# A change to a kernel

A Trainium2 kernel in raw Bass. Each change is traced through the code before it is run; then its result is given, and at the end why.

## The inputs

From the reference program:

~~~python
kernel_name = 'mk_seq_postln_d1_jaxref_r8_41af75'
~~~

The reference program's inputs, by name, type and shape:

~~~text
L0_attn_hidden_states: float32 [8, 512, 128]
L0_attn_W_in: float32 [512, 128]
L0_attn_conv_w: float32 [256, 4]
L0_attn_conv_b: float32 [256]
L0_attn_log_dt: float32 [256]
L0_attn_log_A_real: float32 [256, 8]
L0_attn_A_imag: float32 [256, 8]
L0_attn_C_re: float32 [256, 8]
L0_attn_C_im: float32 [256, 8]
L0_attn_D: float32 [256]
L0_attn_W_out: float32 [128, 256]
L0_ffn_gate_w: float32 [8, 128]
L0_ffn_gate_b: float32 [8]
L0_ffn_expert_bias: float32 [8]
L0_ffn_w1: float32 [8, 128, 512]
L0_ffn_b1: float32 [8, 512]
L0_ffn_w2: float32 [8, 512, 128]
L0_ffn_b2: float32 [8, 128]
~~~

## The kernel

This version passes the check below. Parts that the changes do not touch are left out, as marked.

~~~python
import math
from contextlib import ExitStack
import numpy as np
import concourse.bass as bass
from concourse import mybir
F32 = mybir.dt.float32
I32 = mybir.dt.int32
U32 = mybir.dt.uint32
ALU = mybir.AluOpType
ACT = mybir.ActivationFunctionType
AX = mybir.AxisListType
P = 128
BATCH, SEQ, DM = 8, 512, 128
CHAN, STATES, TAPS = 256, 8, 4
EXPERTS, DFF = 8, 512
TOKENS = BATCH * SEQ
CHUNK = P
CHUNKS = SEQ // CHUNK
TILES = TOKENS // P
PAIRS = TILES // 2
GH = 8
STRIPS, STRIP = 4, 32
PAIR = GH // STRIPS
GROUPS = CHAN // GH
LAGS = CHUNKS - 1
SCOLS = LAGS * BATCH
KLEN = CHUNK + 1
KROW = 2 * CHUNK
BLOCKS = TILES + EXPERTS - 1
REGION = TOKENS + P
EMPTY_ROW = EXPERTS // 2 * REGION
SLOT_ROWS = EMPTY_ROW + P
FILL_ROWS = 7
FILL_TURNS = SLOT_ROWS // P // FILL_ROWS
FILLS = (5, 5, 5, 4)
KINDS = EXPERTS + 1
MANY = 1000.0
PHASES = ((4, 8), (6, 16))
assert all(blocks <= 4 * quads - (EXPERTS - 1) and blocks % 4 == 0 for quads, blocks in PHASES)
QUADS = TILES // 4
SHORT_PAUSE, PAUSED_STORES = 128, 24
ROW = DM + 4
TOKEN_COL = DM
NO_TOKEN = 1 << 17
MAGNITUDE = 0x7fffffff
FCH = DFF // P
EPS = 1e-5
MAGIC = float(1.5 * 2 ** 23)
TWO_PI = 6.2831850
QUARTER = float(math.pi / 2)
TURN = float(1.0 / (2.0 * math.pi))
T_SLOTS = 8
LAG_ORDER = (3, 1, 2)
X_BANKS, Z_BANKS = (4, 5, 0, 1), (2, 3, 6, 7)
LEAD = 3
WARMING = 3
A_BATCH = 4
XPAD = TAPS - 1
FIRST = 2 * GH
EARLY = 14
UP_BANKS, SLOT_BANKS, DOWN_BANKS = (0, 1, 4, 5), (2, 3), (6, 7)
AHEAD = 2
HT_LEAD, F1_LEAD = 3, 2
ROWS_RING, OUT_RING, STAGE_RING, DEEP = 12, 12, 4, 4
PAIRED = BLOCKS - 5
assert PAIRED % 2 == 0 and PAIRED % DEEP == 2 and BLOCKS % DEEP == 3
X1_RING = 8
assert BLOCKS == 3 * ROWS_RING + 3
def wait_past(engine, semaphore, count):
    if not isinstance(count, int) or count > 0:
        engine.wait_ge(semaphore, count)
def wait_apart(engine, semaphore, count):
    if not isinstance(count, int) or count > 0:
        engine.wait_ge(semaphore, count)
        engine.nop(nofuse=True)
def build(nc, hidden_t, w_in_t, conv_w, conv_b, states, d_skip, w_out, gate_w_t,
          gate_b, expert_bias, w1, b1, w2, b2, out):
    kext = nc.dram_tensor("kernel_rows", [CHAN, KROW], F32).ap()
    rows_dram = nc.dram_tensor("decay_and_turns", [2, P * GROUPS], F32).ap()
    toeplitz = bass.AP(kext.tensor, 0, [[1, P], [KROW, CHAN], [1, CHUNK]])
    slots_dram = nc.dram_tensor("dispatched_rows", [SLOT_ROWS, ROW], F32).ap()
    out_rows = out.rearrange("b l d -> (b l) d")
    ctx = ExitStack()
    with ctx:
        def sb(name, shape, dt=F32):
            return ctx.enter_context(nc.sbuf_tensor(name, shape, dt))
        def sem(name):
            return ctx.enter_context(nc.semaphore(name))
        banks = ctx.enter_context(nc.psum_tensor("banks", [P, 8 * 512], F32))
        bank = [banks[:, i * 512:(i + 1) * 512] for i in range(8)]
        def backwards(i, at, count):
            return bass.AP(banks[:, :].tensor, i * 512 + at, [[8 * 512, P], [CHUNK, count], [-1, CHUNK]])
        X = sb("X", [P, CHAN, TILES])
        Z = sb("Z", [P, CHAN, TILES])
        BR = sb("BR", [P, 3 * 4096])
        CR = sb("CR", [P, GROUPS * KLEN])
        TR = sb("TR", [P, T_SLOTS * GH * CHUNK])
        RE = sb("RE", [P, 4096 + 3840])
        RW, EN = RE[:, 0:4096], RE[:, 4096:]
# ... lines 100 to 108 left out
        XT = sb("XT", [P, A_BATCH, XPAD + SEQ])
# ... lines 110 to 112 left out
        BC = Wx[:, :, :].rearrange("p t c -> p (t c)").rearrange("p (k m c) -> p k m c", k=2, m=4)
        V = Win[:, 0:2 * GH * SCOLS].rearrange("p (k h c) -> p k h c", k=2, h=GH)
# ... lines 115 to 129 left out
        ident = sb("ident", [P, P])
        LATE = 2048 + 384
        before = Win[:, 2 * GH * SCOLS:]
# ... lines 133 to 138 left out
        XG = EN[:, 2816:3328].rearrange("p (k h t) -> p k h t", k=2, h=GH)
        YT = EN[:, 3328:3840].rearrange("p (k c) -> p k c", k=2)
        GT = RW[:, 0:2048].rearrange("p (s k c) -> p s k c", s=2, k=4)
# ... lines 142 to 150 left out
        LG = EN[:, 3712:3744].rearrange("p (k e) -> p k e", k=4)
        first = EN[:, 3744:3776].rearrange("p (k e) -> p k e", k=4)
        top = EN[:, 3776:3784].rearrange("p (i k) -> p i k", i=2)
        def late(at, shape, dt=F32):
            view = CR[:, LATE + 768 + at:LATE + 768 + at + shape]
            return view if dt == F32 else view.bitcast(dt)
# ... lines 157 to 165 left out
        bexp = late(176, BLOCKS + 1, I32)
# ... lines 167 to 170 left out
        OH = EN[:, 0:80].rearrange("p (s e k) -> p s e k", s=2, e=EXPERTS)
# ... lines 172 to 182 left out
        XS = rows_home[:, 0:ROWS_RING * ROW].rearrange("p (s c) -> p s c", s=ROWS_RING)
        F = rows_home[:, 2048:2048 + OUT_RING * DM].rearrange("p (s c) -> p s c", s=OUT_RING)
        stage_home = Z[:, :, :].rearrange("p t c -> p (t c)")
        WS = stage_home[:, 0:STAGE_RING * DFF].rearrange("p (s c) -> p s c", s=STAGE_RING)
        HT = stage_home[:, 2048:2048 + DEEP * DFF].rearrange("p (s c) -> p s c", s=DEEP)
        XsT = stage_home[:, 4096:4096 + DEEP * P].rearrange("p (s c) -> p s c", s=DEEP)
# ... lines 189 to 260 left out
        s_gt = sem("gated_t_copied")
# ... lines 262 to 279 left out
        s_be2 = sem("block_experts_ready")
# ... lines 281 to 285 left out
        s_oc = sem("one_hot_constants_ready")
        s_ew = sem("expert_weights_loaded")
        s_xs = [sem(f"slots_loaded{k}") for k in range(ROWS_RING)]
        s_ep = sem("slots_transposed")
        s_ext = sem("slots_t_copied")
        s_up = sem("hidden_summed")
        s_ws = [sem(f"first_weights_staged{k}") for k in range(STAGE_RING)]
# ... lines 293 to 301 left out
        s_f7 = sem("normalized_ready")
        s_out = [sem(f"out_stored{k}") for k in range(OUT_RING)]
        LOG_DT, LOG_A, A_IM, C_RE, C_IM = range(5)
        (DT, EA, AR, AI, TURNS, TH, EM1, ER, CM1, WR, WI, T1, T2, PP, QQ, AXX, AYY, MX, RAT, PHI, AMP, DEN, T3,
         T4) = range(24)
        def block_of(step, behind):
            n = step - behind
            return n if 0 <= n < BLOCKS else None
        def table_values(engine, which, n, last):
            return nc.values_load_multi_w_load_instructions(
                which[0:1, n:n + 4] if isinstance(n, int) else which[0:1, bass.ds(n, 4)], engines=[engine.engine], min_val=0, max_val=last,
                skip_runtime_bounds_check_because="the table is counted on the chip and clamped to its range")[1]
        def projected(slot, k):
            at = (k % 2) * (DM + EXPERTS)
            return bank[2 + slot * 2 + k // 2][:, at:at + DM + EXPERTS]
        def all_projected(slot, first_col, cols):
            pair = banks[:, (2 + slot * 2) * 512:(4 + slot * 2) * 512].rearrange("p (b c) -> p b c", b=2)
            return pair[:, :, 0:2 * (DM + EXPERTS)].rearrange("p b (k c) -> p b k c", k=2)[:, :, :, first_col:first_col + cols]
        def quad_of(step, behind):
            n = step - behind
            if not 0 <= n < QUADS:
                return None
            return n, n % 2, (n + A_BATCH) % BATCH
        def stage_weights(queue, n, e):
            wait_past(queue, s_up, n - (STAGE_RING - 1))
            queue.dma_start(WS[:, n % STAGE_RING, :], w1.rearrange("e d f -> (e d) f")[bass.ds(e * P, P), :])\
                 .then_inc(s_ws[n % STAGE_RING], 16)
        def load_batch(queue, b):
            slot = b % A_BATCH
            queue.dma_start(XT[:, slot, XPAD:], hidden_t[:, b, :]).then_inc(s_xt[slot], 16)
        block = ctx.enter_context(nc.Block(no_gpsimd_drain=True))
        @block.sync
        def _(sp):
            sp.dma_start(prm[:, :, :], states).then_inc(s_params, 16)
            sp.dma_start(cw_row[:, :], conv_w.rearrange("t c -> (t c)").unsqueeze(0)).then_inc(s_cw, 16)
            for b in range(2, A_BATCH):
                load_batch(sp, b)
# ... lines 339 to 366 left out
            def load_toeplitz(r, k):
                group = r * T_SLOTS + k
                if not isinstance(r, int):
                    sp.wait_ge(s_tm, group - (T_SLOTS - 1))
                sp.dma_start(Tring[:, k, :, :], toeplitz[:, bass.ds(group * GH, GH), :]).then_inc(s_t[k], 16)
# ... lines 372 to 379 left out
            sp.dma_start(B1, b1).then_inc(s_b1, 16)
            sp.dma_start(W2.rearrange("p e q -> p (e q)"), w2).then_inc(s_ew, 16)
            sp.dma_start(B2.rearrange("p e d -> p (e d)"), b2.to_broadcast([P, EXPERTS * DM])).then_inc(s_ew, 16)
            for n in range(QUADS - A_BATCH):
                sp.wait_ge(s_o, n * 4 + 4)
                load_batch(sp, n)
            last_row = EMPTY_ROW
            def load_slots(n, row):
                slot, turn = n % ROWS_RING, n // ROWS_RING
                if turn:
                    old = n - ROWS_RING
                    sp.wait_ge(s_out[old % OUT_RING], (old // OUT_RING + 1) * 16)
                sp.dma_start(XS[:, slot, :], slots_dram[bass.ds(row, P), :]).then_inc(s_xs[slot], 16)
            sp.wait_ge(s_be2, 1)
            experts = table_values(sp, bexp, 0, EXPERTS - 1)
            for n in range(STAGE_RING):
                stage_weights(sp, n, experts[n])
            sp.wait_ge(s_first, 1)
            rows = table_values(sp, first_row, 0, last_row)
            sp.wait_ge(s_tp, QUADS * 4)
            ends = [blocks for quads, blocks in PHASES]
            placed = [quads for quads, blocks in PHASES] + [QUADS]
# ... lines 402 to 405 left out
            for g in range(4, BLOCKS, 4):
                if g in ends:
                    phase = ends.index(g) + 1
                    sp.wait_ge(s_be2, phase + 1)
                    sp.wait_ge(s_first, phase + 1)
                    for n in range(placed[phase - 1], placed[phase]):
# ... lines 412 to 417 left out
            for k in range(OUT_RING):
                sp.wait_ge(s_out[k], 16 * ((BLOCKS - 1 - k) // OUT_RING + 1))
        @block.gpsimd
        def _(pool):
# ... lines 422 to 447 left out
            def group_tables(r, k):
                g = r * 2 + k
                wait_apart(pool, s_s, g - 1)
                one = bass.ds(g, 1)
                falls = decay.rearrange("p m (s n g) -> p (m s) n g", s=STRIPS, g=GROUPS)[:, :, :, one].rearrange("p m n g -> p m (n g)")
                nc.gpsimd.tensor_tensor(
                    BC[:, k, 0:LAGS, :].rearrange("p m (s r n) -> p (m s) r n", s=STRIPS, r=2),
                    Btab[:, :, :, :, :, one].rearrange("p m s r n g -> p (m s) r (n g)"),
                    falls.unsqueeze(2).to_broadcast([P, LAGS * STRIPS, 2, PAIR * STATES]), ALU.mult).then_inc(s_bc, 1)
# ... lines 457 to 459 left out
            def up_or_down(view, first_up, step_up, first_down, step_down):
                pairs = view.rearrange("p (q r) -> p r q", r=2)
                for r, at, step in ((0, first_up, step_up), (1, first_down, step_down)):
                    nc.gpsimd.iota(pairs[:, r, :], [[step, EXPERTS // 2]], base=at, channel_multiplier=0,
                                   allow_small_or_imprecise_dtypes=True)
# ... lines 465 to 485 left out
            def apart(columns):
                pauses[0] += 1
                nc.gpsimd.memset(pause[:, 0:columns], 0.0).then_inc(s_pause, 1)
                pool.wait_ge(s_pause, pauses[0])
            def quad_ready(n):
                wait_apart(pool, s_pos, n + 1)
                wait_apart(pool, s_x1, n + 1)
            def dispatch(n, k):
                batch = (n + A_BATCH) % BATCH
                pool.indirect_dma_start(slots_dram, bass.IndirectOffsetOnAxis(pos[:, batch, k:k + 1], 0),
                                        X1[:, batch, k, :], None).then_inc(s_sc[batch], 16)
            def store(n):
                slot = n % OUT_RING
                wait_apart(pool, s_f7, n + 1)
                if n < PAUSED_STORES:
                    apart(SHORT_PAUSE)
                pool.indirect_dma_start(
                    out_rows, bass.IndirectOffsetOnAxis(XS[:, n % ROWS_RING, TOKEN_COL:TOKEN_COL + 1].bitcast(U32), 0),
                    F[:, slot, :], None, bounds_check=TOKENS - 1, oob_is_err=False).then_inc(s_out[slot], 16)
            nc.gpsimd.memset(before, 0.0).then_inc(s_cconst, 1)
            pool.wait_ge(s_cconst, 1)
# ... lines 507 to 534 left out
        def _(act):
# ... lines 536 to 545 left out
            def c_decay(groups):
                for g in groups:
                    last = nc.scalar.activation(Ctab[:, g, :], jrow[:, :], ACT.Exp, scale=sm[:, AR, g:g + 1])
                last.then_inc(s_ce, 1)
# ... lines 550 to 554 left out
            def keep_z(i, k):
                n = i * 4 + k
                if n == PAIRS - 1:
                    act.wait_ge(s_zlast, 1)
                else:
                    act.wait_ge(s_a, n + 1)
                nc.scalar.activation(z_groups[:, k % 2, :, :, i * 2 + k // 2, :],
                                     bank[Z_BANKS[k]][:, :].rearrange("p (j g c) -> p j g c", j=2, c=GH), ACT.Copy)\
                  .then_inc(s_z, 1)
            def state_sines(i):
                for q, scale, bias in ((1, TWO_PI, 0.0), (0, -TWO_PI, quarter[:, :])):
                    rows = Btab[:, LAG_ORDER[i] - 1, :, q, :, :].rearrange("p s n g -> p s (n g)")
                    if i == 0:
                        act.wait_ge(s_bt, 2)
                    elif q:
                        act.wait_ge(s_bw, i * 4 + 4)
                        nc.scalar.activation(Btab[:, LAG_ORDER[i] - 1, :, 0, :, :].rearrange("p s n g -> p s (n g)"), rows, ACT.Abs)\
                          .then_inc(s_ba, 1)
                    else:
                        act.wait_ge(s_ba, i)
                    nc.scalar.activation(rows, rows, ACT.Sin, scale=scale, bias=bias).then_inc(s_bs, 1)
            def state_decay(lag):
                nc.scalar.activation(decay[:, lag, :], decay_row, ACT.Exp, scale=tau[:, lag:lag + 1]).then_inc(s_be, 1)
            def c_sines(half):
                part = turnsC[:, half * 16:half * 16 + 16, :].rearrange("p g j -> p (g j)")
                act.wait_ge(s_ct, half + 1)
                nc.scalar.activation(part, part, ACT.Sin, scale=TWO_PI).then_inc(s_cs, 1)
            def c_turns(half):
                act.wait_ge(s_phi, 1)
                for g in range(half * 16, half * 16 + 16):
                    last = nc.scalar.activation(turnsC[:, g, :], jrow[:, :], ACT.Identity, scale=sm[:, TURNS, g:g + 1],
                                                bias=sm[:, PHI, g:g + 1])
                last.then_inc(s_cl, 1)
# ... lines 588 to 615 left out
            nc.scalar.activation(ssq[:, 0, 0:1], epscol[:, :], ACT.Silu).then_inc(s_silu, 1)
            nc.scalar.activation(ssq[:, 1, 0:1], epscol[:, :], ACT.Copy).then_inc(s_cc, LEAD)
            keep_z(3, 2)
            def group_input(r, k):
                g = r * 2 + k
                wait_past(act, s_s, g - 1)
                nc.scalar.activation(XG[:, k, :, :], X[:, bass.ds(g * GH, GH), :], ACT.Silu).then_inc(s_xg, 1)
            def group_product(r, k):
                g = r * 2 + k
                wait_past(act, s_y, g)
                nc.scalar.activation(BC[:, k, LAGS, :], Ctab[:, bass.ds(g, 1), 1:KLEN].rearrange("p g j -> p (g j)"),
                                     ACT.Copy).then_inc(s_cc, 1)
                act.wait_ge(s_tm, g + 1)
                later_first = backwards(k, CHUNK - 1, 2)
                nc.scalar.activation(YT[:, k, :].rearrange("p (j u) -> p j u", j=2), later_first, ACT.Copy).then_inc(s_yt, 1)
            act.wait_ge(s_xfirst, 1)
            group_input(0, 0)
# ... lines 633 to 637 left out
            def gate_silu(r):
                part = Z[:, bass.ds(r * 2 * GH, 2 * GH), :].rearrange("p c t -> p (c t)")
                nc.scalar.activation(part, part, ACT.Silu).then_inc(s_zs, 1)
            def groups_and_gate(r):
                for k in range(2):
                    group_product(r, k)
                    group_input(r + 1, k)
                gate_silu(r + 1)
# ... lines 646 to 651 left out
            def copy_gated(s):
                at = quad_of(s, 0)
                if at:
                    n, slot, batch = at
                    wait_past(act, s_o, n * 4 - 4)
                    for j in range(2 if n else 1):
                        act.wait_ge(s_tp, n * 4 + (j * 2 + 2))
                        nc.scalar.activation(GT[:, slot, j * 2:j * 2 + 2, :].rearrange("p k c -> p (k c)"), bank[j],
                                             ACT.Copy).then_inc(s_gt, 1)
            def squares(s):
                at = quad_of(s, 1)
                if at:
                    n, slot, batch = at
                    wait_past(act, s_rs, n - 1)
                    for k in range(4):
                        act.wait_ge(s_o, n * 4 + (k // 2 * 2 + 2))
                        wait_past(act, s_sq, n * 4 + k)
                        nc.scalar.activation(square, projected(slot, k)[:, 0:DM], ACT.Square,
                                             accum_out=ssq[:, slot, k:k + 1]).then_inc(s_sq, 1)
            def deviation(s):
                at = quad_of(s, 1)
                if at:
                    n, slot, batch = at
                    act.wait_ge(s_sq, n * 4 + 4)
                    act.wait_ge(s_sqrt, 1)
                    nc.scalar.activation(sd[:, slot, :], ssq[:, slot, :], ACT.Sqrt, scale=1.0 / DM, bias=epscol[:, :])\
                      .then_inc(s_sd, 1)
            nc.scalar.activation(sd[:, 0, 0:1], epscol[:, :], ACT.Sqrt).then_inc(s_sqrt, 1)
            for s in range(QUADS + 1):
                if s not in (1, 2):
                    copy_gated(s)
                squares(s)
                deviation(s)
                if s in (1, 2):
                    copy_gated(s)
            def copy_slots(t, j):
                n = t * DEEP + j
                act.wait_ge(s_ep, n + 1)
                wait_past(act, s_up, n - (DEEP - 1))
                nc.scalar.activation(XsT[:, j % DEEP, :], bank[SLOT_BANKS[j % 2]][:, 0:P], ACT.Copy).then_inc(s_ext, 1)
            def expert_deviations(t, j, part):
                act.wait_ge(s_f4, t * DEEP + (j + 1))
                nc.scalar.activation(esd[:, part], emv[:, part, 1], ACT.Sqrt, bias=epscol[:, :]).then_inc(s_f5, 1)
            def bias_and_relu(t, j, experts):
                n = t * DEEP + j
                act.wait_ge(s_up, n + 1)
                wait_past(act, s_dn, n - (DEEP - 1))
                for c in range(FCH):
                    last = nc.scalar.activation(HT[:, j, c * P:c * P + P], bank[UP_BANKS[j]][:, c * P:c * P + P],
                                                ACT.Relu, bias=B1[:, bass.ds(experts[j] * FCH + c, 1)])
                last.then_inc(s_ht, 1)
            def hidden_turn(t, deviations):
                experts = table_values(act, bexp, t * DEEP, EXPERTS - 1)
                for j in range(DEEP):
                    copy_slots(t, j + 1)
                    if j % 2 and deviations:
                        expert_deviations(t, j - DEEP, slice(j - 1, j + 1))
                    bias_and_relu(t, j, experts)
            act.wait_ge(s_be2, 1)
            nc.scalar.activation(HT[:, 0, 0:1], epscol[:, :], ACT.Copy).then_inc(s_ht, HT_LEAD)
            act.wait_ge(s_ht, HT_LEAD)
            act.wait_ge(s_b1, 16)
            copy_slots(0, 0)
            hidden_turn(0, False)
            hidden_turn(1, True)
            act.wait_ge(s_be2, 2)
            hidden_turn(2, True)
            hidden_turn(3, True)
            act.wait_ge(s_be2, 4)
            turns = BLOCKS // DEEP
            with act.Fori(4, turns) as t:
                hidden_turn(t, True)
            experts = table_values(act, bexp, turns * DEEP, EXPERTS - 1)
            copy_slots(turns, 1)
            bias_and_relu(turns, 0, experts)
            copy_slots(turns, 2)
            expert_deviations(turns, 1 - DEEP, slice(0, 2))
            bias_and_relu(turns, 1, experts)
            expert_deviations(turns, 2 - DEEP, slice(2, 3))
            bias_and_relu(turns, 2, experts)
            expert_deviations(turns, 3 - DEEP, slice(3, 4))
            for j in range(3):
                expert_deviations(turns, j, slice(j, j + 1))
        @block.vector
        def _(dve):
            steps = [0]
            def done(instruction):
                steps[0] += 1
                instruction.then_inc(s_vstep, 1)
                dve.wait_ge(s_vstep, steps[0])
# ... lines 742 to 763 left out
            def bias(i, k):
                n = i * 4 + k
                dve.wait_ge(s_a, n + 1)
                b = bass.ds(i * 2 + k // 2, 1)
                tt(x_pairs[:, :, k % 2, :, b].rearrange("p c j b -> p j (c b)"),
                   bank[X_BANKS[k]][:, :].rearrange("p (j c) -> p j c", j=2),
                   cbias[:, :].unsqueeze(1).to_broadcast([P, 2, CHAN]), ALU.add).then_inc(s_xb, 1)
            def state_turns(i, step):
                lag = tau[:, LAG_ORDER[i] - 1:LAG_ORDER[i]]
                for half in range(2):
# ... lines 774 to 778 left out
                    if step == 0:
                        ts(cosine.bitcast(I32), row, lag, None, ALU.mult).then_inc(s_bw, 1)
                    elif step == 1:
                        stt(sine, row, lag, cosine.bitcast(I32), ALU.mult, ALU.subtract).then_inc(s_bw, 1)
                    else:
                        ts(cosine.bitcast(U32), sine.bitcast(U32), MAGNITUDE, None, ALU.bitwise_and).then_inc(s_bt, 1)
            dve.wait_ge(s_cb, 16)
            dve.wait_ge(s_const, 1)
# ... lines 787 to 818 left out
            done(tt(v(T1), v(RAT), v(RAT), ALU.mult))
            ts(v(T3), v(T1), 1.0, None, ALU.add).then_inc(s_rat, 1)
            dve.wait_ge(s_rat, 1)
            done(tt(v(T1), v(EA), v(EA), ALU.mult))
# ... lines 823 to 829 left out
            def reflect(condition, about):
                done(ts(v(T2), v(PHI), -2.0, about, ALU.mult, ALU.add))
                done(tt(v(T2), v(T2), v(T1), ALU.mult))
                done(tt(v(PHI), v(PHI), v(T2), ALU.add))
# ... lines 834 to 839 left out
            dve.wait_ge(s_const, 1)
            ts(v(PHI), v(PHI), phase[:, :], None, ALU.add).then_inc(s_phi, 1)
            dve.wait_ge(s_hyp, 1)
            done(tt(v(AMP), v(T4), v(DEN), ALU.mult))
# ... lines 844 to 847 left out
            def c_fraction(half):
                dve.wait_ge(s_cl, half + 1)
                wait_past(dve, s_ct, half)
                part, whole = turnsC[:, half * 16:half * 16 + 16, :], wholeC
                done(ts(whole, part, MAGIC, MAGIC, ALU.add, ALU.subtract))
                tt(part, part, whole, ALU.subtract).then_inc(s_ct, 1)
            def c_table(half):
                part = slice(half * 16, half * 16 + 16)
                dve.wait_ge(s_ce, 2)
                dve.wait_ge(s_cs, half + 1)
                tt(Ctab[:, part, :], Ctab[:, part, :], turnsC[:, part, :], ALU.mult).then_inc(s_c, 1)
# ... lines 859 to 898 left out
            def states(r, k):
                g = r * 2 + k
                dve.wait_ge(s_s, g + 1)
                wait_past(dve, s_y, g)
                shape = [P, STRIPS, PAIR, SCOLS]
                stt(V[:, k, :, :].rearrange("p (s h) c -> p s h c", s=STRIPS),
                    bank[6 + k][:, 0:PAIR * SCOLS].rearrange("p (h c) -> p h c", h=PAIR).unsqueeze(1).to_broadcast(shape),
                    sm[:, AMP, bass.ds(g, 1)],
                    mask8[:, :].rearrange("p (s h) -> p s h", s=STRIPS).unsqueeze(3).to_broadcast(shape), ALU.mult, ALU.mult)\
                    .then_inc(s_v, 1)
            def output(r, k):
                g = r * 2 + k
                group = X[:, bass.ds(g * GH, GH), :]
                gates = Z[:, bass.ds(g * GH, GH), :].rearrange("p h t -> p (h t)").rearrange("p (t h) -> p h t", h=GH)
                dve.wait_ge(s_zs, r + 1)
                dve.wait_ge(s_y, g + 2)
                tt(group, bank[4 + k][:, 0:GH * TILES].rearrange("p (h t) -> p h t", h=GH), gates, ALU.mult).then_inc(s_yc, 1)
            dve.wait_ge(s_a, PAIRS)
            dve.wait_ge(s_const, 3)
            dve.wait_ge(s_late, 64)
            ts(centre[:, 0:DM], ident[:, :], 1.0 / DM, None, ALU.subtract).then_inc(s_ctr, 1)
            tt(gbias[:, 2, :], gbias[:, 0, :], gbias[:, 1, :], ALU.add).then_inc(s_ctr, 1)
            states(0, 0)
# ... lines 922 to 928 left out
            dve.wait_ge(s_gwp, 1)
            nc.vector.tensor_copy(centre[:, DM:], bank[2][:, 0:EXPERTS]).then_inc(s_gw, 1)
            output(GROUPS // 2 - 1, 1)
            dve.wait_ge(s_wop, 1)
            nc.vector.tensor_copy(Wo.rearrange("p j c -> p (j c)"), bank[3][:, 0:2 * (DM + EXPERTS)])\
              .then_inc(s_wox, 1)
            def scale(s):
                at = quad_of(s, 1)
                if at:
                    n, slot, batch = at
                    dve.wait_ge(s_sd, n + 1)
                    nc.vector.reciprocal(rs[:, slot, :], sd[:, slot, :]).then_inc(s_rs, 1)
            def each_expert(a):
                return a.unsqueeze(2).to_broadcast([P, 4, EXPERTS])
            def hot(slot):
                return OH[:, slot, :, 0:4].rearrange("p e k -> p k e")
# ... lines 945 to 968 left out
            def normalize_quad(s):
                at = quad_of(s, 1)
                if at:
                    n, slot, batch = at
                    tt(X1[:, batch, :, 0:DM].rearrange("p (b k) c -> p b k c", b=2), all_projected(slot, 0, DM),
                       rs[:, slot, :].rearrange("p (b k) -> p b k", b=2).unsqueeze(3).to_broadcast([P, 2, 2, DM]),
                       ALU.mult).then_inc(s_x1, 1)
# ... lines 976 to 992 left out
            def kinds_of(at, end):
                count = end - at
                shape = [P, count, KINDS]
                return (count, lambda a: a.unsqueeze(1).to_broadcast(shape), brow[:, 0:count].unsqueeze(2).to_broadcast(shape),
                        passed[:, 0:count, :], begun[:, 0:count, :], block_rows[:, 0:count, :])
# ... lines 998 to 1013 left out
            def experts_of_blocks(at, end):
                count, each_kind, each_block, over, under, rows = kinds_of(at, end)
                tt(c(3), c(2), c(1), ALU.subtract)
                done(tt(over, each_kind(c(2)), each_block, ALU.is_le))
                tt(under, each_kind(c(3)), each_block, ALU.is_le)
                done(nc.vector.tensor_reduce(bexpf[:, 0:count], over, AX.X, ALU.add))
                ts(bexp[:, at:end], bexpf[:, 0:count], EXPERTS - 1.0, None, ALU.min).then_inc(s_be2, 2 if at == PHASES[-1][1] else 1)
                if at:
                    done(tt(c(4), c(3), c(5), ALU.subtract))
            def rows_of_kinds(at, end):
                count, each_kind, each_block, over, under, rows = kinds_of(at, end)
                tt(c(4), c(4) if at else c(3), back, ALU.mult)
                done(tt(under, under, over, ALU.subtract))
                done(tt(c(4), c(4), base, ALU.add))
            def rows_of_blocks(at, end):
                count, each_kind, each_block, over, under, rows = kinds_of(at, end)
                done(tt(rows, row_steps[:, 0:count, :], each_kind(c(4)), ALU.add))
                done(tt(rows, rows, under, ALU.mult))
                done(nc.vector.tensor_reduce(bstart[:, 0:count], rows, AX.X, ALU.add))
                nc.vector.tensor_copy(first_row[:, at:end], bstart[:, 0:count]).then_inc(s_first, 1)
                dve.wait_ge(s_first, 1 + sum(at >= blocks_then for quads_then, blocks_then in PHASES))
            dve.wait_ge(s_yc, GROUPS + LEAD)
# ... lines 1036 to 1042 left out
            dve.wait_ge(s_tp, 4)
            nc.vector.tensor_copy(GT[:, 0, 2:4, :].rearrange("p k c -> p (k c)"), bank[1]).then_inc(s_gt, 1)
            for s in range(QUADS + 2):
                if s != QUADS:
# ... lines 1047 to 1064 left out
            rows_of_blocks(PHASES[0][1], PHASES[1][1])
            dve.wait_ge(s_ew, 32)
            dve.wait_ge(s_be2, 1)
            def second_bias(n, e):
                slot = n % OUT_RING
                dve.wait_ge(s_ep, n + 1)
                wait_past(dve, s_out[slot], n // OUT_RING * 16)
                tt(F[:, slot, :], XS[:, n % ROWS_RING, 0:DM], B2[:, bass.ds(e, 1), :].rearrange("p e d -> p (e d)"), ALU.add)\
                  .then_inc(s_f2, 1)
            def residual(n):
                slot = n % OUT_RING
                dve.wait_ge(s_dn, n + 1)
                dve.wait_ge(s_f2, n + 1)
                tt(F[:, slot, :], bank[DOWN_BANKS[n % 2]][:, 0:P], F[:, slot, :], ALU.add).then_inc(s_f1, 1)
            def deviations_then(n):
                return n // 2 + 1 if n < PAIRED else PAIRED // 2 + n - PAIRED + 1
            def scales_of(n):
                part = slice(n % DEEP, n % DEEP + (2 if n < PAIRED else 1))
                dve.wait_ge(s_f5, deviations_then(n))
                nc.vector.reciprocal(ers[:, part], esd[:, part]).then_inc(s_f6, 1)
            def normalize(n):
                slot, deep = n % OUT_RING, n % DEEP
                dve.wait_ge(s_f6, deviations_then(n))
                ts(F[:, slot, :], F[:, slot, :], emv[:, deep, 0:1], ers[:, deep:deep + 1], ALU.subtract, ALU.mult)\
                  .then_inc(s_f7, 1)
            def moments(n):
                slot, deep = n % OUT_RING, n % DEEP
                dve.wait_ge(s_f1, n + (F1_LEAD + 1))
                nc.vector.bn_stats(est[:, deep, :], F[:, slot, :]).then_inc(s_f3, 1)
            def mean_and_variance(n):
                deep = n % DEEP
                wait_apart(dve, s_f3, n + 1)
                nc.vector.bn_aggr(emv[:, deep, :], est[:, deep, :]).then_inc(s_f4, 1)
            experts = table_values(dve, bexp, 0, EXPERTS - 1)
            second_bias(0, experts[0])
            for new in range(BLOCKS):
                residual(new)
                if new >= 2 and new % 2 == 0 and new <= PAIRED:
                    scales_of(new - 2)
                if 2 <= new < PAIRED + 2:
                    normalize(new - 2)
                moments(new)
                if new > PAIRED:
                    scales_of(new - 1)
                    mean_and_variance(new)
                    normalize(new - 1)
                else:
                    mean_and_variance(new)
                if new == 0:
                    blocks_by_expert(QUADS, PHASES[1][1])
                elif new == 1:
                    experts_of_blocks(PHASES[1][1], BLOCKS + 1)
                elif new == 2:
                    rows_of_kinds(PHASES[1][1], BLOCKS + 1)
                elif new == 3:
                    rows_of_blocks(PHASES[1][1], BLOCKS + 1)
                if new + 1 < BLOCKS:
                    if new % 4 == 3:
                        if new + 1 == PHASES[0][1]:
                            dve.wait_ge(s_be2, 2)
                        elif new + 1 == PHASES[1][1]:
                            dve.wait_ge(s_be2, 4)
                        experts = table_values(dve, bexp, new + 1, EXPERTS - 1)
                    second_bias(new + 1, experts[(new + 1) % 4])
            scales_of(BLOCKS - 1)
            normalize(BLOCKS - 1)
        @block.tensor
        def _(pe):
            mm = nc.tensor.matmul
            def project_gates(k, j, slot):
                at = XPAD + (k % 2 * 2 + j) * CHUNK
                return mm(bank[Z_BANKS[k]][:, j * CHAN:(j + 1) * CHAN], XT[:, slot, at:at + CHUNK], Win[:, CHAN:],
                          start=True, stop=True)
            def project(i, k):
                n = i * 4 + k
                batch = i * 2 + k // 2
                slot = batch % A_BATCH
                pe.wait_ge(s_xt[slot], (batch // A_BATCH + 1) * 16)
                wait_past(pe, s_xb, n - 3)
                wait_past(pe, s_z, n - 3)
                if i == 3 and k >= 2:
                    pe.wait_ge(s_kx, k - 1)
                def project_x(j):
                    chunk = k % 2 * 2 + j
                    for tap in range(TAPS):
                        at = chunk * CHUNK + tap
                        last = mm(bank[X_BANKS[k]][:, j * CHAN:(j + 1) * CHAN], XT[:, slot, at:at + CHUNK], Wx[:, tap, :],
                                  start=(tap == 0), stop=(tap == TAPS - 1))
                    return last
                def project_z(j):
                    return project_gates(k, j, slot)
                if n < PAIRS - 1:
                    for j in range(2):
# ... lines 1158 to 1160 left out
                    last.then_inc(s_a, 1)
                else:
                    project_x(0)
                    project_x(1).then_inc(s_a, 1)
# ... lines 1165 to 1210 left out
            def convolve(r, k):
                g = r * T_SLOTS + k
                yt = bank[k % 2]
                xg = XG[:, k % 2, :, :]
                pe.wait_ge(s_xg, g + 1)
                pe.wait_ge(s_t[k], (r + 1) * 16)
                pe.wait_ge(s_yt, g + (LEAD - 1))
                for h in range(GH):
                    at, part = h // 4 * P, h % 4 * TILES
                    last = mm(yt[part:part + TILES, at:at + P], xg[:, h, :], Tring[:, k, h, :], start=True, stop=True)
                last.then_inc(s_tm, 1)
            def finish(r, k):
                g, slot = r * T_SLOTS + k, k % 2
                y = bank[4 + slot]
                pe.wait_ge(s_yt, g + (LEAD + 1))
                pe.wait_ge(s_yc, g + (LEAD - 1))
                for j in range(2):
                    mm(y[:, j * P:(j + 1) * P], YT[:, slot, j * P:(j + 1) * P], ident[:, :], start=(j == 0), stop=False,
                       is_transpose=True)
                pe.wait_ge(s_v, g + (LEAD + 1))
                pe.wait_ge(s_cc, g + (LEAD + 1))
                mm(y[:, 0:GH * TILES].rearrange("p (h t) -> p h t", h=GH)[:, :, BATCH:], BC[:, slot, LAGS, :],
                   V[:, slot, :, :], start=False, stop=True).then_inc(s_y, 1)
# ... lines 1234 to 1244 left out
            pe.wait_ge(s_late, 64)
            mm(bank[2][:, 0:EXPERTS], centre[:, 0:DM], gwT[:, :], start=True, stop=True).then_inc(s_gwp, 1)
            finish(GROUPS // T_SLOTS - 1, T_SLOTS - 1)
            pe.wait_ge(s_gw, 1)
# ... lines 1249 to 1254 left out
            def transpose_gated(s):
                at = quad_of(s, 0)
                if at:
                    n, slot, batch = at
                    for k in range(4):
                        wait_past(pe, s_gt, n * 2 + (k // 2 - 1))
                        for j in range(2):
                            at = (k % 2) * 256 + j * P
                            last = nc.tensor.transpose(bank[k // 2][:, at:at + P], X[:, j * P:j * P + P, batch + k * BATCH],
                                                       ident[:, :])
                        last.then_inc(s_tp, 1)
            def output_projection(s):
                at = quad_of(s, 1)
                if at and at[0] < 2:
                    n, slot, batch = at
                    pe.wait_ge(s_wox, 1)
                    pe.wait_ge(s_xt[batch % A_BATCH], 32 + 16 * (batch < A_BATCH))
                    def unchanged(k):
                        at = XPAD + k * CHUNK
                        mm(projected(slot, k), XT[:, batch % A_BATCH, at:at + CHUNK], centre[:, :], start=True, stop=False)
                    unchanged(0)
                    unchanged(2)
                    for k in range(4):
                        if k % 2:
                            unchanged(k)
                        pe.wait_ge(s_gt, n * 2 + (k // 2 + 1 if n else 2))
                        for j in range(2):
                            last = mm(projected(slot, k), GT[:, slot, k, j * P:j * P + P], Wo[:, j, :], start=False,
                                      stop=(j == 1))
                        last.then_inc(s_o, 1)
                elif at:
                    n, slot, batch = at
                    wait_past(pe, s_x1, n - 1)
                    wait_past(pe, s_sq, (n - 1) * 4)
                    pe.wait_ge(s_wox, 1)
                    pe.wait_ge(s_xt[batch % A_BATCH], 32 + 16 * (batch < A_BATCH))
                    for k in range(4):
                        pe.wait_ge(s_gt, n * 2 + (k // 2 + 1 if n else 2))
                        at = XPAD + k * CHUNK
                        mm(projected(slot, k), XT[:, batch % A_BATCH, at:at + CHUNK], centre[:, :], start=True, stop=False)
                        for j in range(2):
                            last = mm(projected(slot, k), GT[:, slot, k, j * P:j * P + P], Wo[:, j, :], start=False,
                                      stop=(j == 1))
                        last.then_inc(s_o, 1)
            def count(s):
                at = quad_of(s, 2)
                if at:
                    n, slot, batch = at
                    pe.wait_ge(s_oh, n + 1)
                    pe.wait_ge(s_oc, 2)
                    wait_past(pe, s_pl, (n - 1) * 4)
                    counted = bank[6 + slot][:, 0:40]
                    mm(counted, before[:, :], OH[:, slot, :, :].rearrange("p e k -> p (e k)"), start=True, stop=False)
                    pe.wait_ge(s_upto, n + 1)
                    mm(counted, ones[:, :], upto[:, slot, :], start=False, stop=True).then_inc(s_cp, 1)
            pe.wait_ge(s_cconst, 2)
            for s in range(QUADS + 1):
                if s not in (1, 2):
                    transpose_gated(s)
                output_projection(s)
                if s in (1, 2):
                    transpose_gated(s)
                count(s)
            def transpose_slots(r, m):
                n, slot = r * ROWS_RING + m, m % ROWS_RING
                pe.wait_ge(s_xs[slot], (r + (m // ROWS_RING + 1)) * 16)
                wait_past(pe, s_ext, n - 1)
                nc.tensor.transpose(bank[SLOT_BANKS[m % 2]][:, 0:P], XS[:, slot, 0:DM], ident[:, :]).then_inc(s_ep, 1)
            def up(r, m):
                n, stage = r * ROWS_RING + m, m % STAGE_RING
                pe.wait_ge(s_ws[stage], (r * (ROWS_RING // STAGE_RING) + (m // STAGE_RING + 1)) * 16)
                pe.wait_ge(s_ext, n + 1)
                wait_past(pe, s_ht, n + (HT_LEAD - 3))
                for c in range(FCH):
                    last = mm(bank[UP_BANKS[m % 4]][:, c * P:c * P + P], WS[:, stage, c * P:c * P + P], XsT[:, m % DEEP, :],
                              start=True, stop=True)
                last.then_inc(s_up, 1)
            def down(r, m, experts):
                n = r * ROWS_RING + m
                pe.wait_ge(s_ht, n + (HT_LEAD + 1))
                pe.wait_ge(s_f1, n + (F1_LEAD - 1))
                e = bass.ds(experts[m % 4], 1)
                for c in range(FCH):
                    last = mm(bank[DOWN_BANKS[m % 2]][:, 0:P], HT[:, m % DEEP, c * P:c * P + P],
                              W2[:, e, c * DM:(c + 1) * DM].rearrange("p e d -> p (e d)"),
                              start=(c == 0), stop=(c == FCH - 1))
                last.then_inc(s_dn, 1)
            pe.wait_ge(s_sq, (QUADS - 1) * 4)
            pe.wait_ge(s_x1, QUADS - 1)
            transpose_slots(0, 0)
            transpose_slots(0, 1)
            up(0, 0)
            count(QUADS + 1)
            pe.wait_ge(s_ew, 32)
            pe.wait_ge(s_be2, 1)
            transpose_slots(0, 2)
            up(0, 1)
            with pe.Fori(0, BLOCKS // ROWS_RING) as r:
                pe.wait_ge(s_be2, r + 1)
                for m in range(ROWS_RING):
                    if m == 4:
                        pe.wait_ge(s_be2, r + 2)
                    transpose_slots(r, m + 3)
                    if m == 0:
                        pe.wait_ge(s_sq, QUADS * 4)
                        pe.wait_ge(s_x1, QUADS)
                    up(r, m + 2)
                    if m == 0:
                        pe.wait_ge(s_pl, QUADS * 4)
                    if m % 4 == 0:
                        experts = table_values(pe, bexp, r * ROWS_RING + m, EXPERTS - 1)
                    down(r, m, experts)
            tail = BLOCKS // ROWS_RING
            up(tail, 2)
            experts = table_values(pe, bexp, BLOCKS - 3, EXPERTS - 1)
            for m in range(3):
                down(tail, m, experts)
_ORDER = ("hidden_t", "w_in_t", "conv_w", "conv_b", "states", "d_skip",
          "w_out", "gate_w_t", "gate_b", "expert_bias", "w1", "b1", "w2", "b2")
def kernel(**inputs):
# ... lines 1375 to 1379 left out
    def by_group(x):
        return x.reshape((GH, GROUPS) + x.shape[1:]).swapaxes(0, 1).reshape(x.shape)
    def by_state(x):
        x = x.reshape(STRIPS, PAIR, GROUPS, STATES).transpose(0, 1, 3, 2).reshape(STRIPS, 1, PAIR * STATES, GROUPS)
        return _np.concatenate([x, x], axis=1).reshape(P, GROUPS)
    hidden = a["L0_attn_hidden_states"]
    w_in = a["L0_attn_W_in"]
    laid = {
        "hidden_t": hidden.transpose(2, 0, 1),
        "w_in_t": _np.concatenate([by_group(w_in[:CHAN]), by_group(w_in[CHAN:])]).T,
        "conv_w": by_group(a["L0_attn_conv_w"]).T,
        "conv_b": by_group(a["L0_attn_conv_b"])[None],
        "states": _np.stack([by_state(x) for x in (
            _np.broadcast_to(a["L0_attn_log_dt"][:, None], (CHAN, STATES)), a["L0_attn_log_A_real"],
# ... lines 1394 to 1406 left out
    for name in _ORDER:
        x = _np.ascontiguousarray(laid[name])
        arrays[name] = x
        args.append(nc.dram_tensor(name, x.shape, _mybir.dt.from_np(x.dtype), kind="ExternalInput").ap())
    args.append(nc.dram_tensor("out", (BATCH, SEQ, DM), F32, kind="ExternalOutput").ap())
# ... lines 1412 to 1415 left out
~~~

## The check

Each version is built for the chip and then run in the instruction-level simulator with its race detector on. The run must end, and the outputs must be finite and agree with the reference within bounds. A version can fail by a data race, a semaphore race, a deadlock, NaN or inf, wrong values, a read of memory that it has not written, or a refusal by the build. The simulator fills memory that was never written with NaN and refuses most reads of bytes that still belong to an earlier tile.

## Change 1, to the kernel above

~~~diff
--- before.py
+++ after.py
@@ -317,6 +317,8 @@
         def all_projected(slot, first_col, cols):
             pair = banks[:, (2 + slot * 2) * 512:(4 + slot * 2) * 512].rearrange("p (b c) -> p b c", b=2)
             return pair[:, :, 0:2 * (DM + EXPERTS)].rearrange("p b (k c) -> p b k c", k=2)[:, :, :, first_col:first_col + cols]
+        def first_turned(n):
+            return bank[UP_BANKS[1]][:, n * P:n * P + P]
         def quad_of(step, behind):
             n = step - behind
             if not 0 <= n < QUADS:
@@ -684,11 +686,13 @@
                 deviation(s)
                 if s in (1, 2):
                     copy_gated(s)
-            def copy_slots(t, j):
+            def copy_slots(t, j, turned=None):
                 n = t * DEEP + j
+                if turned is None:
+                    turned = bank[SLOT_BANKS[j % 2]][:, 0:P]
                 act.wait_ge(s_ep, n + 1)
                 wait_past(act, s_up, n - (DEEP - 1))
-                nc.scalar.activation(XsT[:, j % DEEP, :], bank[SLOT_BANKS[j % 2]][:, 0:P], ACT.Copy).then_inc(s_ext, 1)
+                nc.scalar.activation(XsT[:, j % DEEP, :], turned, ACT.Copy).then_inc(s_ext, 1)
             def expert_deviations(t, j, part):
                 act.wait_ge(s_f4, t * DEEP + (j + 1))
                 nc.scalar.activation(esd[:, part], emv[:, part, 1], ACT.Sqrt, bias=epscol[:, :]).then_inc(s_f5, 1)
@@ -703,7 +707,8 @@
             def hidden_turn(t, deviations):
                 experts = table_values(act, bexp, t * DEEP, EXPERTS - 1)
                 for j in range(DEEP):
-                    copy_slots(t, j + 1)
+                    if deviations or j:
+                        copy_slots(t, j + 1)
                     if j % 2 and deviations:
                         expert_deviations(t, j - DEEP, slice(j - 1, j + 1))
                     bias_and_relu(t, j, experts)
@@ -711,7 +716,8 @@
             nc.scalar.activation(HT[:, 0, 0:1], epscol[:, :], ACT.Copy).then_inc(s_ht, HT_LEAD)
             act.wait_ge(s_ht, HT_LEAD)
             act.wait_ge(s_b1, 16)
-            copy_slots(0, 0)
+            copy_slots(0, 0, first_turned(0))
+            copy_slots(0, 1, first_turned(1))
             hidden_turn(0, False)
             hidden_turn(1, True)
             act.wait_ge(s_be2, 2)
@@ -1118,7 +1124,7 @@
                     rows_of_kinds(PHASES[1][1], BLOCKS + 1)
                 elif new == 3:
                     rows_of_blocks(PHASES[1][1], BLOCKS + 1)
-                if new + 1 < BLOCKS:
+                if new + 1 < PAIRED - 1:
                     if new % 4 == 3:
                         if new + 1 == PHASES[0][1]:
                             dve.wait_ge(s_be2, 2)
@@ -1126,6 +1132,15 @@
                             dve.wait_ge(s_be2, 4)
                         experts = table_values(dve, bexp, new + 1, EXPERTS - 1)
                     second_bias(new + 1, experts[(new + 1) % 4])
+                elif new <= PAIRED:
+                    early = 2 * new - PAIRED + 3
+                    if early % 4 == 3:
+                        second_bias(early, experts[3])
+                        experts = table_values(dve, bexp, early + 1, EXPERTS - 1)
+                        second_bias(early + 1, experts[0])
+                    else:
+                        for n in (early, early + 1):
+                            second_bias(n, experts[n % 4])
             scales_of(BLOCKS - 1)
             normalize(BLOCKS - 1)
         @block.tensor
@@ -1314,12 +1329,14 @@
                 output_projection(s)
                 if s in (1, 2):
                     transpose_gated(s)
-                count(s)
-            def transpose_slots(r, m):
+                if s != QUADS:
+                    count(s)
+            def transpose_slots(r, m, into=None):
                 n, slot = r * ROWS_RING + m, m % ROWS_RING
+                turned = bank[SLOT_BANKS[m % 2]][:, 0:P] if into is None else into
                 pe.wait_ge(s_xs[slot], (r + (m // ROWS_RING + 1)) * 16)
                 wait_past(pe, s_ext, n - 1)
-                nc.tensor.transpose(bank[SLOT_BANKS[m % 2]][:, 0:P], XS[:, slot, 0:DM], ident[:, :]).then_inc(s_ep, 1)
+                nc.tensor.transpose(turned, XS[:, slot, 0:DM], ident[:, :]).then_inc(s_ep, 1)
             def up(r, m):
                 n, stage = r * ROWS_RING + m, m % STAGE_RING
                 pe.wait_ge(s_ws[stage], (r * (ROWS_RING // STAGE_RING) + (m // STAGE_RING + 1)) * 16)
@@ -1339,16 +1356,18 @@
                               W2[:, e, c * DM:(c + 1) * DM].rearrange("p e d -> p (e d)"),
                               start=(c == 0), stop=(c == FCH - 1))
                 last.then_inc(s_dn, 1)
+            pe.wait_ge(s_gt, QUADS * 2)
+            for m in range(2):
+                transpose_slots(0, m, first_turned(m))
+            up(0, 0)
+            count(QUADS)
+            pe.wait_ge(s_ew, 32)
+            pe.wait_ge(s_be2, 1)
             pe.wait_ge(s_sq, (QUADS - 1) * 4)
             pe.wait_ge(s_x1, QUADS - 1)
-            transpose_slots(0, 0)
-            transpose_slots(0, 1)
-            up(0, 0)
-            count(QUADS + 1)
-            pe.wait_ge(s_ew, 32)
-            pe.wait_ge(s_be2, 1)
             transpose_slots(0, 2)
             up(0, 1)
+            count(QUADS + 1)
             with pe.Fori(0, BLOCKS // ROWS_RING) as r:
                 pe.wait_ge(s_be2, r + 1)
                 for m in range(ROWS_RING):
~~~

### Trace

1. Hunks in order.
- H1: new `first_turned(n)` = `bank[1][:, n*128:n*128+128]` (`UP_BANKS[1]` = 1).
- H2: `copy_slots` takes an optional source; `XsT`, `s_ep`, `s_up`, `s_ext` unchanged.
- H3: `hidden_turn(0, False)` drops `copy_slots(0, 1)`.
- H4: ScalarE copies blocks 0 and 1 from bank 1, back to back.
- H5: the regular `second_bias` runs only while `new + 1 < PAIRED - 1`.
- H6: the last `second_bias` calls run early in pairs; `F`, `XS`, `bexp`, `s_ep`, `s_out`, `s_f2`.
- H7: `count(QUADS)` leaves the loop; `transpose_slots` takes a destination.
- H8: TensorE prologue: `s_gt` wait, two transposes into bank 1, `up(0, 0)`, `count(8)`, later the `s_sq`/`s_x1` waits, `count(9)` after `up(0, 1)`; banks 0, 1, 2, 6, 7.

2. Constants: `TILES` = 32, `BLOCKS` = 39, `PAIRED` = 34, `QUADS` = 8, `DEEP` = 4, both rings 12.

3. Do earlier readers of banks 0 and 1 finish before the prologue writes them? `copy_gated` reads `bank[j]`: one increment of `s_gt` for quad 0, two for each of quads 1 to 7, 15 in all. VectorE's copy of `bank[1]` adds one. The total is 16 = `QUADS * 2`, so `pe.wait_ge(s_gt, QUADS * 2)` is the final value and covers every read. The removed waits `s_sq` ≥ 28 and `s_x1` ≥ 7 guarded banks 2 and 3 (quad 6, slot 0). They now stand before `transpose_slots(0, 2)`, the first write to bank 2.

4. Do the two transposes overlap ScalarE's reads of bank 1? TensorE:
- m = 0: waits `s_xs[0]` ≥ 16; `wait_past(pe, s_ext, -1)` emits nothing; writes columns 0 to 127; `s_ep` = 1.
- m = 1: waits `s_xs[1]` ≥ 16; `wait_past(pe, s_ext, 0)` emits nothing; writes columns 128 to 255; `s_ep` = 2.

ScalarE: `copy_slots(0, 0, first_turned(0))` has `act.wait_ge(s_ep, n + 1)` with n = 0, so it needs only `s_ep` ≥ 1 and then reads columns 0 to 127 of bank 1. The second transpose waits on no ScalarE semaphore, and the first copy does not wait for `s_ep` = 2. The waits just before the copy (`s_be2` ≥ 1, `s_ht`, `s_b1`) concern VectorE, ScalarE itself and a DMA. ScalarE's last earlier wait on TensorE is `s_o` ≥ 32 in `squares`, raised before both transposes. Before the change the two transposes went to banks 2 and 3, so the missing wait cost nothing. Now a TensorE write and a ScalarE read share bank 1 on all 128 partitions with no order between them. The Trainium skill, "PSUM — Partial Sum Buffer", states that two engines on one bank and quadrant collide even at disjoint columns, and that guards must go by bank, not by address. This is a PSUM bank conflict. The missing order exists on every schedule; overlap in time depends on when ScalarE arrives.

5. Later uses of bank 1. `up(0, 1)` writes `bank[UP_BANKS[1]]` after `pe.wait_ge(s_ext, n + 1)` = 2, which follows both copies. `up(0, 0)` writes bank 0 while the second copy reads bank 1, so those two do not meet. The transposes are fp32 single matmuls, and nothing accumulates onto them.

6. Order and count of `s_ext`. Copy 0, copy 1, then `hidden_turn(0, False)`: j = 0 has no copy, j = 1..3 copy n = 2, 3, 4. The order stays 0, 1, 2, … and each block is copied once. n = 2 reads `SLOT_BANKS[0]` = bank 2, where `transpose_slots(0, 2)` wrote after `s_ext` ≥ 1.

7. The moved counts. `count(8)` has n = 6, slot 0, bank 6, and now follows `up(0, 0)`. Can that stall? The transposes need `s_xs[0]`, `s_xs[1]`; the sync queue waits `s_be2` ≥ 1, `s_first` ≥ 1, `s_tp` ≥ 32. The first phase rests on 4 quads, whose counts (n ≤ 3) are still in the loop. The lines that load the first slots and VectorE's quad loop are left out, so this cannot be followed further. ScalarE reaches copy 0 after `squares(8)` and `deviation(8)`, whose waits are `s_rs` ≥ 6, `s_o`, `s_sq`, `s_sqrt`.
`count(9)` has n = 7, bank 7, and follows `up(0, 1)`. That needs `s_ext` ≥ 2 and `s_ht` ≥ 1, both available without count 7. `s_x1` ≥ 7 now stands between the two counts, after `count(8)`. `down(0, 0)` still waits `s_pl` ≥ 32 before writing bank 6. No cycle shows in the printed lines.

8. The early `second_bias` calls by hand. Regular branch: new ≤ 31, last call n = 32 with a table for 32..35.
- new = 32: early = 33; n = 33, 34 with `experts[1]`, `experts[2]`.
- new = 33: early = 35; n = 35 with `experts[3]`, table for 36..39, n = 36 with `experts[0]`.
- new = 34: early = 37; n = 37, 38 with `experts[1]`, `experts[2]`.
- new ≥ 35: none.

Each block appears once and in order, so `s_f2` ≥ n + 1 in `residual` keeps its meaning. `bexp` has 40 columns, and `s_be2` ≥ 4 was met at new = 15.

9. Can the early `s_ep` waits close a cycle? On TensorE, step n issues transpose n+3, up n+2, down n.
- new = 32 needs `s_ep` ≥ 35: transpose 34, step 31, already behind `residual(32)`.
- new = 33 needs transpose 36, step 33, before down 33, which `residual(33)` already awaited.
- new = 34 needs transpose 38, step 35, issued after down 34. It waits `s_xs[2]` ≥ 64 (load 38 follows store 26) and `s_ext` ≥ 37. Copy 36 sits at t = 8, j = 3, before that trip's `expert_deviations`, after `bias_and_relu` of block 34, which down 34 needed. Transpose 36 and `s_up` ≥ 33 are done, so it proceeds.

The `s_out` waits: n = 35 slot 11 needs 32 (store 23), n = 38 slot 2 needs 48 (store 26). Those stores depend on `normalize` calls long past. Slots 9, 10, 11, 0, 1, 2 of `F` are each written only after that wait, so no live block is overwritten.

10. Weighing. The early biases close on their `s_ep` and `s_out` waits, the copy order is intact, and `s_gt` ≥ 16 protects the first write to bank 1. One fault is left: `transpose_slots(0, 1, first_turned(1))` writes bank 1 with no order against `copy_slots(0, 0, first_turned(0))` reading it. It comes at the start of the expert phase, before any later fault could show. The columns are disjoint, so the outcome turns on the detector guarding by bank, and the check counts a bank conflict as a race. A stall through the unseen quad loop is possible but unsupported by the printed lines. The forecast is a data race on PSUM bank 1.

Verdict before the run: it fails with a data race (chance of passing: 25 in 100).

### Result

The version failed with a data race.

~~~text
PsumBankConflict: PSUM bank conflict (core 0): PE WRITE(banks) and the earlier Activation READ(banks) both use PSUM bank 1, partitions 0-31, and nothing orders them: the earlier instruction is Activation instruction #274 and engine PE is only synchronized with Activation instructions through #262.
Prior Instruction I-1816 : ACT Activation wait:S[slots_transposed]>=1 out=[dt.float32@Z_set+4096:[[8192, 128], [1, 128]]] in=[dt.float32@banks_set+512:[[4096, 128], [1, 128]], 0, 1, 0] func=ActivationFunctionType.Copy  update:S[slots_t_copied]++1
Current Instruction I-5101 :  PE Matmult wait:S[slots_loaded1]>=16 out=[dt.float32@banks_set+640:[[4096, 128], [1, 128]]] in=[dt.float32@ident_set:[[128, 128], [1, 128]], dt.float32@X_set+132:[[8192, 128], [1, 128]]] start_tensor_calc=True stop_tensor_calc=True is_transpose=True tile_size=(128, 128) tile_position=(0, 0)  update:S[slots_transposed]++1
~~~

## Trying a fix

Step 4 found it. Activation #274 is the copy of block 0, reading bank 1 from offset 512 after `slots_transposed` ≥ 1; the PE write at offset 640, waiting only on `slots_loaded1` ≥ 16, is the transpose of block 1. ScalarE must wait for both transposes before its first read.

~~~diff
--- before.py
+++ after.py
@@ -716,4 +716,5 @@
             nc.scalar.activation(HT[:, 0, 0:1], epscol[:, :], ACT.Copy).then_inc(s_ht, HT_LEAD)
             act.wait_ge(s_ht, HT_LEAD)
+            act.wait_ge(s_ep, 2)
             act.wait_ge(s_b1, 16)
             copy_slots(0, 0, first_turned(0))
~~~

Both bank 1 transposes now precede both copies, and `up(0, 1)` already waits for `s_ext` ≥ 2. Neither transpose waits on `s_ext`, so the new wait closes no cycle, and no count changes. The failed run reached the second transpose, so the first slots load without `count(8)`. The remaining risk is a later fault in the moved counts or the early `second_bias` calls; steps 7 to 9 found none, so a pass is likely. Chance of passing: 88 in 100.

The patched version passed the check.

The pass confirms that `act.wait_ge(s_ep, 2)` cures the fault (not run on a chip). It gives up the overlap of the first copy with the second transpose, and so with the load of block 1. No run tested the early `second_bias` calls or the moved counts alone. "ScalarE must wait for both transposes before its first read" is too strong: `pe.wait_ge(s_ext, 1)` before the second transpose would order the pair too.

## Why change 1 failed

The deciding rule comes from the Trainium skill, "PSUM — Partial Sum Buffer": two engines on one bank and quadrant collide even at disjoint columns.

A chip would be harmed whenever the two accesses overlap in time: that page reports a collision error with status 1004 and mostly wrong data for the reader (not run on a chip).

The trace in hindsight. Step 4 decided it: it named the pair, the empty `wait_past(pe, s_ext, 0)` and the bank rule. Step 7 rested on left-out lines (the first slot loads, VectorE's quad loop) and said so; step 9 took load 38 to depend only on store 26, though the sync queue's loop is partly left out. The trace named no second fault, and the pass showed none. The result settles step 10's doubt: the detector guards by bank at disjoint columns. The patched version keeps the moved counts and the early `second_bias` calls, so the suspected stall does not occur there in the simulator.

To carry over. When two TensorE outputs share a PSUM bank and a 32-partition quadrant, check that each write is ordered against another engine's access to any columns there. Evaluate ring waits such as `wait_past(pe, s_ext, n - 1)` at the first trips, where they may emit nothing.
